# Overlap tuning in a raw-semaphore Perceiver block: one prologue rope tile moved from GpSimd to VectorE, softmax steps and late weight splits re-timed, hi/lo split matmuls reordered so the high parts start before the low parts are ready

A Trainium2 kernel in raw Bass, reviewed for correctness before it was run.

## The reference

~~~python
import numpy as np
import jax
import jax.numpy as jnp
def _softmax(x, axis=-1):
    return jax.nn.softmax(x, axis=axis)
def _gelu(x):
    return jax.nn.gelu(x, approximate=True)
def _silu(x):
    return jax.nn.silu(x)
def _sigmoid(x):
    return jax.nn.sigmoid(x)
def _layernorm(x, axis=-1, eps=1e-05):
    m = jnp.mean(x, axis=axis, keepdims=True)
    v = jnp.var(x, axis=axis, keepdims=True)
    return (x - m) / jnp.sqrt(v + eps)
def _scatter_add(tgt, idx, src, axis=0):
    return tgt.at[idx].add(src)
def _segment_sum(src, seg, n):
    return jax.ops.segment_sum(src, seg, n)
kernel_name = 'mk_perceiver_d1_seqx_r8_78c792'
def setup_inputs(seed: int=0):
    np.random.seed(seed)
    _w = jnp.asarray
    def _rec_inputs():
        import jax
        import jax.numpy as jnp
        _rk = jax.random.key(seed)
        x = -0.0003929 + 0.9999 * jax.random.normal(jax.random.fold_in(_rk, 1), (16, 64, 512), jnp.float32)
        _lenS = 64 - jax.random.randint(jax.random.fold_in(_rk, 7), (16,), 0, max(1, 64 // 4) + 1, jnp.int32)
        _lenS2 = 128 - jax.random.randint(jax.random.fold_in(_rk, 8), (16,), 0, max(1, 128 // 4) + 1, jnp.int32)
        _ctx_4096P = jax.random.normal(jax.random.fold_in(_rk, 11), (16, 16, 512), jnp.float32)
        _ctx_4096c = jax.random.dirichlet(jax.random.fold_in(_rk, 511), 0.3 * jnp.ones((16,), jnp.float32), (16, 128))
        _ctx_4096t = jnp.einsum('bsk,bkd->bsd', _ctx_4096c, _ctx_4096P)
        _ctx_4096t = _ctx_4096t * jax.lax.rsqrt(jnp.mean(jnp.square(_ctx_4096t)) + 1e-12) * 0.953939
        ctx_4096 = 2.81802e-05 + 1.00001 * (_ctx_4096t + 0.3 * jax.random.normal(jax.random.fold_in(_rk, 611), (16, 128, 512), jnp.float32))
        return (x, ctx_4096)
    x, ctx_4096 = _rec_inputs()
    def _L0_xattn_setup():
        import jax, jax.numpy as jnp
        import numpy as np
        EMB_DIM = 512
        NHEADS = 32
        KVHEADS = 8
        HEAD_DIM = 128
        ROPE_BASE = 10000.0
        def _rope(x):
            B, H, S, D = x.shape
            inv_freq = 1.0 / ROPE_BASE ** (jnp.arange(0, D, 2, dtype=jnp.float32) / D)
            ang = jnp.arange(S, dtype=jnp.float32)[:, None] * inv_freq[None, :]
            cos = jnp.concatenate([jnp.cos(ang), jnp.cos(ang)], axis=-1)
            sin = jnp.concatenate([jnp.sin(ang), jnp.sin(ang)], axis=-1)
            x1, x2 = (x[..., :D // 2], x[..., D // 2:])
            rot = jnp.concatenate([-x2, x1], axis=-1)
            return x * cos + rot * sin
        key = jax.random.key(seed)
        ks = jax.random.split(key, 7)
        B, S = (2, 256)
        std_qk = EMB_DIM ** (-0.5)
        std_vd = (1.0 / (EMB_DIM * NHEADS * HEAD_DIM) ** 0.5) ** 0.5
        return {'q': jax.random.normal(ks[0], (B, S, EMB_DIM), jnp.float32), 'k': jax.random.normal(ks[1], (B, S, EMB_DIM), jnp.float32), 'v': jax.random.normal(ks[2], (B, S, EMB_DIM), jnp.float32), 'Wq': jax.random.normal(ks[3], (NHEADS * HEAD_DIM, EMB_DIM), jnp.float32) * std_qk, 'Wk': jax.random.normal(ks[4], (KVHEADS * HEAD_DIM, EMB_DIM), jnp.float32) * std_qk, 'Wv': jax.random.normal(ks[5], (KVHEADS * HEAD_DIM, EMB_DIM), jnp.float32) * std_vd, 'Wd': jax.random.normal(ks[6], (EMB_DIM, NHEADS * HEAD_DIM), jnp.float32) * std_vd}
    _L0_xattn_all = _L0_xattn_setup()
    _L0_xattn_in = {k: v for k, v in _L0_xattn_all.items() if k in ('Wq', 'Wk', 'Wv', 'Wd')}
    del _L0_xattn_all
    def _L0_attn_setup():
        import jax, jax.numpy as jnp
        import numpy as np
        import math
        B, L, D, H = (32, 64, 512, 32)
        HD = D // H
        key = jax.random.key(seed)
        ks = jax.random.split(key, 9)
        s = 1.0 / math.sqrt(D)
        return {'x': jax.random.normal(ks[0], (B, L, D), jnp.float32), 'Wq': jax.random.normal(ks[1], (D, D), jnp.float32) * s, 'bq': jax.random.normal(ks[2], (D,), jnp.float32) * s, 'Wk': jax.random.normal(ks[3], (D, D), jnp.float32) * s, 'bk': jax.random.normal(ks[4], (D,), jnp.float32) * s, 'Wv': jax.random.normal(ks[5], (D, D), jnp.float32) * s, 'bv': jax.random.normal(ks[6], (D,), jnp.float32) * s, 'Wo': jax.random.normal(ks[7], (D, D), jnp.float32) * s, 'bo': jax.random.normal(ks[8], (D,), jnp.float32) * s}
    _L0_attn_all = _L0_attn_setup()
    _L0_attn_in = {k: v for k, v in _L0_attn_all.items() if k in ('Wq', 'bq', 'Wk', 'bk', 'Wv', 'bv', 'Wo', 'bo')}
    del _L0_attn_all
    def _L0_ffn_setup():
        import jax, jax.numpy as jnp
        import numpy as np
        MAX_THRESHOLD = 1.0 / 8.0
        SCALING = 32.0 / 16.0
        key = jax.random.key(seed)
        ks = jax.random.split(key, 8)
        B_, S, D, O, E, R = (4, 256, 512, 512, 8, 16)
        sd = 1.0 / np.sqrt(D)
        return {'x': jax.random.normal(ks[0], (B_, S, D), jnp.float32), 'W_base': jax.random.normal(ks[1], (O, D), jnp.float32) * sd, 'b_base': jax.random.normal(ks[2], (O,), jnp.float32) * 0.01, 'W_gate': jax.random.normal(ks[3], (E, D), jnp.float32) * sd, 'W_thr': jax.random.normal(ks[4], (1, D), jnp.float32) * sd, 'b_thr': jax.random.normal(ks[5], (1,), jnp.float32) * 0.01, 'A': jax.random.normal(ks[6], (E, R, D), jnp.float32) * sd, 'B': jax.random.normal(ks[7], (O,), jnp.float32)[None, :, None] * jnp.zeros((E, O, R), jnp.float32) + jax.random.normal(jax.random.fold_in(key, 7), (E, O, R), jnp.float32) * (1.0 / np.sqrt(R))}
    _L0_ffn_all = _L0_ffn_setup()
    _L0_ffn_in = {k: v for k, v in _L0_ffn_all.items() if k in ('W_base', 'b_base', 'W_gate', 'W_thr', 'b_thr', 'A', 'B')}
    del _L0_ffn_all
    return {'x': x, 'ctx_4096': ctx_4096, 'L0_xattn_Wq': _L0_xattn_in['Wq'], 'L0_xattn_Wk': _L0_xattn_in['Wk'], 'L0_xattn_Wv': _L0_xattn_in['Wv'], 'L0_xattn_Wd': _L0_xattn_in['Wd'], 'L0_attn_Wq': _L0_attn_in['Wq'], 'L0_attn_bq': _L0_attn_in['bq'], 'L0_attn_Wk': _L0_attn_in['Wk'], 'L0_attn_bk': _L0_attn_in['bk'], 'L0_attn_Wv': _L0_attn_in['Wv'], 'L0_attn_bv': _L0_attn_in['bv'], 'L0_attn_Wo': _L0_attn_in['Wo'], 'L0_attn_bo': _L0_attn_in['bo'], 'L0_ffn_W_base': _L0_ffn_in['W_base'], 'L0_ffn_b_base': _L0_ffn_in['b_base'], 'L0_ffn_W_gate': _L0_ffn_in['W_gate'], 'L0_ffn_W_thr': _L0_ffn_in['W_thr'], 'L0_ffn_b_thr': _L0_ffn_in['b_thr'], 'L0_ffn_A': _L0_ffn_in['A'], 'L0_ffn_B': _L0_ffn_in['B']}
def reference(x, ctx_4096, L0_xattn_Wq, L0_xattn_Wk, L0_xattn_Wv, L0_xattn_Wd, L0_attn_Wq, L0_attn_bq, L0_attn_Wk, L0_attn_bk, L0_attn_Wv, L0_attn_bv, L0_attn_Wo, L0_attn_bo, L0_ffn_W_base, L0_ffn_b_base, L0_ffn_W_gate, L0_ffn_W_thr, L0_ffn_b_thr, L0_ffn_A, L0_ffn_B):
    import jax
    import jax.numpy as jnp
    def _L0_xattn_ref(q, k, v, Wq, Wk, Wv, Wd):
        import jax, jax.numpy as jnp
        import numpy as np
        EMB_DIM = 512
        NHEADS = 32
        KVHEADS = 8
        HEAD_DIM = 128
        ROPE_BASE = 10000.0
        def _rope(x):
            B, H, S, D = x.shape
            inv_freq = 1.0 / ROPE_BASE ** (jnp.arange(0, D, 2, dtype=jnp.float32) / D)
            ang = jnp.arange(S, dtype=jnp.float32)[:, None] * inv_freq[None, :]
            cos = jnp.concatenate([jnp.cos(ang), jnp.cos(ang)], axis=-1)
            sin = jnp.concatenate([jnp.sin(ang), jnp.sin(ang)], axis=-1)
            x1, x2 = (x[..., :D // 2], x[..., D // 2:])
            rot = jnp.concatenate([-x2, x1], axis=-1)
            return x * cos + rot * sin
        B, Sq, _ = q.shape
        Skv = k.shape[1]
        queries = (q @ Wq.T).reshape(B, Sq, NHEADS, HEAD_DIM).transpose(0, 2, 1, 3)
        keys = (k @ Wk.T).reshape(B, Skv, KVHEADS, HEAD_DIM).transpose(0, 2, 1, 3)
        values = (v @ Wv.T).reshape(B, Skv, KVHEADS, HEAD_DIM).transpose(0, 2, 1, 3)
        queries = _rope(queries)
        keys = _rope(keys)
        exp = NHEADS // KVHEADS
        keys = jnp.repeat(keys, exp, axis=1)
        values = jnp.repeat(values, exp, axis=1)
        scale = HEAD_DIM ** (-0.5)
        scores = jnp.einsum('bhqd,bhkd->bhqk', queries, keys) * scale
        causal = jnp.tril(jnp.ones((Sq, Skv), dtype=bool))
        scores = jnp.where(causal[None, None], scores, jnp.finfo(scores.dtype).min)
        attn = jax.nn.softmax(scores, axis=-1)
        ctx = jnp.einsum('bhqk,bhkd->bhqd', attn, values)
        ctx = ctx.transpose(0, 2, 1, 3).reshape(B, Sq, NHEADS * HEAD_DIM)
        return ctx @ Wd.T
    def _L0_attn_ref(x, Wq, bq, Wk, bk, Wv, bv, Wo, bo):
        import jax, jax.numpy as jnp
        import numpy as np
        import math
        B, L, D, H = (32, 64, 512, 32)
        HD = D // H
        b, l, d = x.shape
        h, hd = (H, HD)
        q = (x @ Wq.T + bq).reshape(b, l, h, hd).transpose(0, 2, 1, 3)
        k = (x @ Wk.T + bk).reshape(b, l, h, hd).transpose(0, 2, 1, 3)
        v = (x @ Wv.T + bv).reshape(b, l, h, hd).transpose(0, 2, 1, 3)
        scores = jnp.einsum('bhqd,bhkd->bhqk', q, k) / math.sqrt(hd)
        causal = jnp.tril(jnp.ones((l, l), bool))
        scores = jnp.where(causal, scores, -jnp.inf)
        att = jax.nn.softmax(scores, axis=-1)
        out = jnp.einsum('bhqk,bhkd->bhqd', att, v)
        out = out.transpose(0, 2, 1, 3).reshape(b, l, d)
        return out @ Wo.T + bo
    def _L0_ffn_ref(x, W_base, b_base, W_gate, W_thr, b_thr, A, B):
        import jax, jax.numpy as jnp
        import numpy as np
        MAX_THRESHOLD = 1.0 / 8.0
        SCALING = 32.0 / 16.0
        base = jnp.einsum('bsd,od->bso', x, W_base) + b_base
        D = x.shape[-1]
        xf = x.reshape(-1, D)
        gate_logits = jax.nn.softmax(xf @ W_gate.T, axis=-1)
        thresholds = jax.nn.sigmoid(xf @ W_thr.T + b_thr) * MAX_THRESHOLD
        adapted = gate_logits - thresholds
        selected = (adapted >= 0).astype(x.dtype)
        weights = adapted * selected
        wsum = jnp.sum(weights, axis=-1, keepdims=True)
        wsum = jnp.where(wsum == 0, jnp.ones_like(wsum), wsum)
        weights = weights / wsum
        h = jnp.einsum('nd,erd->ner', xf, A)
        moe = jnp.einsum('ner,ne,eor->no', h, weights, B) * SCALING
        out = base + moe.reshape(base.shape)
        return out
    x = x + _L0_xattn_ref(_layernorm(x, axis=-1), ctx_4096, ctx_4096, L0_xattn_Wq, L0_xattn_Wk, L0_xattn_Wv, L0_xattn_Wd)
    x = x + _L0_attn_ref(_layernorm(x, axis=-1), L0_attn_Wq, L0_attn_bq, L0_attn_Wk, L0_attn_bk, L0_attn_Wv, L0_attn_bv, L0_attn_Wo, L0_attn_bo)
    x = x + _L0_ffn_ref(_layernorm(x, axis=-1), L0_ffn_W_base, L0_ffn_b_base, L0_ffn_W_gate, L0_ffn_W_thr, L0_ffn_b_thr, L0_ffn_A, L0_ffn_B)
    return x
_drawn_inputs = setup_inputs
def setup_inputs(seed=0):
    import zlib
    import numpy as np
    out = dict(_drawn_inputs(seed))
    spreads = {}
    factors = {'L0_attn_bq': 7.506, 'L0_attn_bk': 8.0, 'L0_ffn_b_base': 8.0}
    for name, (base, spread) in spreads.items():
        noise = np.random.default_rng([zlib.crc32(name.encode()), seed]).standard_normal(out[name].shape)
        drawn = base * np.exp(spread * noise) if base else spread * noise
        out[name] = jnp.asarray(drawn.astype(out[name].dtype))
    for name, factor in factors.items():
        out[name] = (out[name] * factor).astype(out[name].dtype)
    return out
~~~

## The kernel before

This version passed the check below.

Parts that the change does not touch are left out, as marked.

~~~python
from contextlib import ExitStack
import concourse.bass as bass
from concourse import mybir
F32 = mybir.dt.float32
F32R = mybir.dt.float32r
ALU = mybir.AluOpType
ACT = mybir.ActivationFunctionType
AXX = mybir.AxisListType.X
P = 128
B, S, D = 16, 64, 512
KT = D // P
TOK = B * S
NT = TOK // P
HALF = TOK // 2
HB = B // 2
DH = 128
NKV = 8
REP = 4
SH = 32
SD = D // SH
NE, NR = 8, 16
NG = NE + 1
EPS = 1e-5
NEG = -1.0e30
X_SCALE = float(DH) ** -0.5
S_SCALE = float(SD) ** -0.5
MAX_THR = 0.125
SCALING = 2.0
XT = 2 + REP
NU = 2 * NKV
XCH = 2
ST = 3
SCH = 4
NSU = 2 * KT
UNITS = [(0, 0), (1, 0), (0, 1), (1, 1), (2, 0), (3, 0), (2, 1), (3, 1)]
WARM_UP = 16
PIECE = 1024
C_ID, C_COS, C_SIN, C_MASK, C_PAR = 0, 128, 192, 256, 320
NCONST = 322
def build(nc, x, ctxT, w_x, w_s, w_o, w_b, w_ag, w_eb, consts, bias_cols, bias_rows, b_thr, out):
    es = ExitStack()
    with es:
        def sem(name):
            return es.enter_context(nc.semaphore(name))
        def sb(stack, name, shape, dt=F32):
            return stack.enter_context(nc.sbuf_tensor(name, shape, dt))
        X = sb(es, "X", [P, NT, D])
# ... lines 48 to 126 left out
        def pb(name):
            return es.enter_context(nc.psum_tensor(name, [P, 2, 512], F32))
# ... lines 129 to 192 left out
        W_X = 5 * NKV
        WL_X = 3 * NKV
# ... lines 195 to 197 left out
        PD_X = PD_LN2A + 4
        PD_LN2 = PD_X + 4
        PA_X = XT * NU
        N_SM = XCH * NU
        N_SS = SCH * NSU
# ... lines 203 to 208 left out
        N_SELF = len(late)
# ... lines 210 to 212 left out
        LATE_AT = {4: 1, 5: 4, 6: 8, 7: 10, 8: 16, 9: 20}
        BIAS_AT = (6, 7, 11, 12, 14, 15, 18, 19)
        OUT_AT = N_SS - 6
        OUT_SHARE = 6
# ... lines 217 to 236 left out
        def _(sp):
# ... lines 238 to 245 left out
            load_x(0)
            sp.dma_start(cst[:, :], consts).then_inc(s_const, 16)
            load_x(1)
            sp.dma_start(raw[1][:, :], w_x[0, :, 1, :]).then_inc(s_w[1], 16)
# ... lines 250 to 257 left out
            def stream(g, last):
                srcs = [(g, 3), (g, 4)] + ([] if last else [(g + 1, 0), (g + 1, 1), (g + 1, 2)])
                for i, (gg, j) in enumerate(srcs):
# ... lines 261 to 264 left out
                    else:
                        sp.wait_ge(wlo, 3 * g + (3 if i < 2 else 4))
                    sp.dma_start(raw[b][:, :], src).then_inc(s_w[b], 16)
            with sp.Fori(0, NKV - 1) as g:
# ... lines 269 to 278 left out
            for i in range(4):
                late_load(i)
            sp.wait_ge(pj_dve, PD_X)
            sp.dma_start(brow_o[:, :], bias_rows[0]).then_inc(s_row, 16)
            for i in range(4, N_SELF):
                late_load(i)
            sp.wait_ge(proj, PA_X + ST * NSU)
            sp.dma_start(wag[:, :, :], w_ag).then_inc(s_row2, 16)
            sp.dma_start(brow_b[:, :], bias_rows[1]).then_inc(s_row2, 16)
# ... lines 288 to 294 left out
        def _(pool):
            pool.memset(pt[0][:, 0:640].bitcast(F32), 0.0).then_inc(warm_set, 1)
            pool.memset(mhalf[:, :], -0.5).then_inc(mh_set, 1)
            def split_out(v):
                t, h = UNITS[v]
                pool.wait_ge(o_hi, v + 1)
                pool.tensor_tensor(al[:, t, h * HALF:(h + 1) * HALF], ot[v % 2][:, :],
                                   ah[:, t, h * HALF:(h + 1) * HALF].bitcast(F32),
                                   ALU.subtract).then_inc(o_lo, 1)
            def split_lo(n, hi, lo, src):
                pool.wait_ge(whi, n + 1)
# ... lines 306 to 315 left out
            ln_pow(0)
            def rope_tile(u, h, idx):
                par = (h + idx) % 2
                pj_n = XT * u + (1 if idx == 0 else 2 + idx)
                pool.wait_ge(pj_act, pj_n)
                pool.tensor_tensor(sw[par][:, :].rearrange("p (b s) -> p b s", s=S),
                                   sw[par][:, :].rearrange("p (b s) -> p b s", s=S),
                                   rep(cst[:, C_SIN:C_SIN + S], HB), ALU.mult).then_inc(sin_done, 1)
                pool.wait_ge(sin_done, 5 * u + idx + 1)
                o = kr[h][:, :, :] if idx == 0 else qr[h][:, :, idx - 1, :]
                pool.tensor_tensor(o, t1[par][:, :].rearrange("p (b s) -> p b s", s=S),
                                   sw[par][:, :].rearrange("p (b s) -> p b s", s=S),
                                   ALU.add).then_inc(rope, 1)
            def subtract_max(n, c):
                pool.wait_ge(maxed, n + 1)
                s3 = sm4[c][:, :].rearrange("p (n s) -> p n s", s=S)
                pool.tensor_tensor(s3, s3, per_group(mx[:, c, :], 8), ALU.subtract).then_inc(subbed, 1)
            def normalise(n, c):
                pool.wait_ge(recd, n + 1)
                s3 = sm4[c][:, :].rearrange("p (n s) -> p n s", s=S)
                pool.tensor_tensor(s3, s3, per_group(rz[:, c, :], 8), ALU.mult).then_inc(normed, 1)
            split_x(1, 1, 1)
            rope_tile(0, 0, 0)
            split_x(2, 2, 0)
            ln_pow(1)
            for idx in range(1, 5):
                rope_tile(0, 0, idx)
            def phase(u, h, g, nxt):
                subtract_max(2 * u, 0)
                subtract_max(2 * u + 1, 1)
                normalise(2 * u, 0)
                normalise(2 * u + 1, 1)
                rope_tile(u + 1, 1 - h, 0)
                rope_tile(u + 1, 1 - h, 1)
                rope_tile(u + 1, 1 - h, 2)
                rope_tile(u + 1, 1 - h, 3)
                if h == 0 and nxt == "loop":
                    split_x(5 * g + 5, 0, 1)
                rope_tile(u + 1, 1 - h, 4)
                if h == 0 and nxt == "loop":
                    split_x(5 * g + 6, 1, 0)
                    split_x(5 * g + 7, 2, 1)
            with pool.Fori(0, NKV - 1) as g:
                phase(2 * g, 0, g, "loop")
                phase(2 * g + 1, 1, g, "loop")
            phase(NU - 2, 0, NKV - 1, "last")
            def late_lo(i):
                split_lo(W_X + i, late[i][1], late[i][2], late_raw(i))
            late_lo(0)
            subtract_max(N_SM - 2, 0)
            late_lo(1)
            subtract_max(N_SM - 1, 1)
            normalise(N_SM - 2, 0)
            ln_pow(2)
            normalise(N_SM - 1, 1)
            pool.wait_ge(scored, N_SM)
            pool.memset(kb[0][:, :, :, :], 0.0).then_inc(zeroed, 1)
            pool.memset(vc[0][:, :, :, :], 0.0).then_inc(zeroed, 1)
            late_lo(2)
            pool.wait_ge(pv_t, N_SM)
            pool.memset(kb[1][:, :, :, :], 0.0).then_inc(zeroed, 1)
            subtract_max(N_SM, 0)
            subtract_max(N_SM + 1, 1)
            late_lo(3)
            normalise(N_SM, 0)
            normalise(N_SM + 1, 1)
            pool.wait_ge(pj_dve, PD_X)
            pool.memset(vc[1][:, :, :, :], 0.0).then_inc(zeroed, 1)
            ln_pow(3)
            for n in range(N_SS):
                v, c = n // SCH, n % SCH
# ... lines 387 to 393 left out
                if n in BIAS_AT:
                    i = BIAS_AT.index(n)
                    if i == 0:
                        pool.wait_ge(s_row, 16)
                        pool.wait_ge(ln_xn, 2 * NT)
                    pool.tensor_tensor(X[:, i, :], X[:, i, :], brow_o[:, :], ALU.add).then_inc(xbo, 1)
                if v and c == (1 if v == NSU - 2 else 2):
                    split_out(v - 1)
# ... lines 402 to 407 left out
            for i in range(NT):
                pool.wait_ge(ln_xn, 2 * NT + i + 1)
                pool.tensor_tensor(X[:, i, :], X[:, i, :], brow_b[:, :], ALU.add).then_inc(xbo, 1)
        @block.scalar
        def _(act):
            def hi(src, dst, s):
                act.activation(dst, src, ACT.Copy).then_inc(s, 1)
            def split_x(j, b, w_n):
# ... lines 416 to 418 left out
                else:
                    hi(raw[b][:, :], wdh[:, 2 * (j - 3):2 * (j - 3) + 2].rearrange("p k c -> p (k c)"), whi)
            def ln_hi_tile(n, also=None):
                i = n % NT
                act.wait_ge(ln_t, n + 1)
# ... lines 424 to 433 left out
            ctx_hi(0, range(KT))
            def swap_halves(u, h, idx, first):
                par = (h + idx) % 2
                act.wait_ge(t1_done, 5 * u + idx + 1)
                if not (first and idx < 2):
                    act.wait_ge(rope, 5 * u + idx - 1)
                bank = (1 + idx) % 2 if idx else 0
                src = pj[:, bank, :]
                act.activation(sw[par][0:64, :], src[64:128, :], ACT.Copy)
                act.activation(sw[par][64:128, :], src[0:64, :], ACT.Copy).then_inc(pj_act, 1)
            def copy_v(u):
                act.wait_ge(proj, XT * u + 2)
                act.activation(vt[:, :, :, :], pj[:, 1, :].rearrange("p (b s) -> p b s", s=S).unsqueeze(2)
                               .to_broadcast([P, HB, 2, S]), ACT.Copy).then_inc(pj_act, 1)
            def v_hi(u, h):
                act.wait_ge(tp_t, 3 * u + 1)
# ... lines 450 to 484 left out
            def phase(u, h, g, nxt):
# ... lines 486 to 492 left out
                if h == 0:
                    act.wait_ge(pj_dve, PD_LN1 + 8 * g)
                    split_x(3, 1, 2 + 3 * g)
                    split_x(4, 0, 3 + 2 * g)
# ... lines 497 to 515 left out
            def k_tile(v):
                t, h = UNITS[v]
                act.wait_ge(proj, PA_X + ST * v + 1)
                src = pj[:, (ST * v) % 2, :].rearrange("p (b s) -> p b s", s=S)
                for j in range(4):
                    r = slice(32 * j, 32 * j + 32)
                    last = act.activation(kb[v % 2][r, :, j, :], src[r], ACT.Identity, bias=bcol[r, 1, t:t + 1])
                last.then_inc(pj_act, 1)
            def q_tile(v):
                t, h = UNITS[v]
                act.wait_ge(proj, PA_X + ST * v + 2)
                src = pj[:, (ST * v + 1) % 2, :].rearrange("p (b s) -> p b s", s=S)
                for par in range(2):
                    last = act.activation(qm[v % 2][:, :, par, :], src, ACT.Identity,
                                          bias=bqm[:, par, t:t + 1], scale=cst[:, C_PAR + par:C_PAR + par + 1])
                last.then_inc(pj_act, 1)
            def v_tile(v):
                t = v // 2
                act.wait_ge(proj, PA_X + ST * v + 3)
                act.activation(vts[:, :], pj[:, (ST * v + 2) % 2, :], ACT.Copy).then_inc(pj_act, 1)
            def pt_copy(n):
                act.wait_ge(pt_t, n + 1)
# ... lines 538 to 545 left out
            for par in range(2):
                act.activation(bqm[:, par, :], bcol[:, 0, :], ACT.Copy,
                               scale=cst[:, C_PAR + par:C_PAR + par + 1]).then_inc(bq_done, 1)
            u = NU - 1
            exp(2 * u, 0, X_SCALE)
# ... lines 551 to 560 left out
            late_hi(2)
            v_tile(0)
            c_hi(u, 1)
            late_hi(3)
            exp(N_SM, 0, S_SCALE)
            exp(N_SM + 1, 1, S_SCALE)
            act.wait_ge(zeroed, 3)
            k_tile(1)
            q_tile(1)
            for n in range(NT + 4, 2 * NT):
                ln_hi_tile(n)
            v_tile(1)
            for n in range(N_SS):
                v, c = n // SCH, n % SCH
                pt_copy(n)
                if n + 2 < N_SS:
                    exp(N_SM + n + 2, (n + 2) % 4, S_SCALE)
                for i, at in LATE_AT.items():
                    if at == n:
                        late_hi(i)
                if c == 1 and v:
                    out_hi(v - 1)
                if c == 1 and 0 < v < NSU - 1:
                    v_tile(v + 1)
                elif c >= 2 and v + 2 < NSU:
                    (k_tile if c == 2 else q_tile)(v + 2)
                if n >= N_SS - 2:
                    late_hi(N_SELF + n - N_SS + 2)
            out_hi(NSU - 1)
            for n in range(2 * NT, 3 * NT):
                ln_hi_tile(n, xf)
                if n == 2 * NT + 3:
                    late_hi(len(late) - 1)
            act.wait_ge(gate, 3)
            act.activation(ge[:, :, :], ge[:, :, :], ACT.Exp)
            act.activation(gt[:, :], gt[:, :], ACT.Exp, scale=-1.0).then_inc(gexp, 1)
            for i in range(2):
# ... lines 598 to 600 left out
        def _(dve):
# ... lines 602 to 612 left out
            def ln_eps(grp):
                dve.wait_ge(dve_seq, seq[0])
                c = slice(4 * grp, 4 * grp + 4)
                dve.tensor_scalar(veps[:, c], mv[:, c, 1], EPS, None, ALU.add).then_inc(ln_var, 1)
            def ln_apply(n):
                i = n % NT
                if i % 4 == 0:
                    dve.wait_ge(ln_rstd, n // 4 + 1)
                if n >= 4:
                    dve.wait_ge(ln_t, n - 1 if n in (6, 7) else n - 3)
                if n == 2 * NT:
                    dve.wait_ge(pt_t, N_SS)
                dve.tensor_scalar(ln_tmp(n), X[:, i, :], mv[:, i, 0:1], rstd[:, i:i + 1],
                                  ALU.subtract, ALU.mult).then_inc(ln_xn, 1)
            def ln_lo(n):
                i = n % NT
                dve.wait_ge(ln_hi, n + 1)
                dve.tensor_tensor(xl[:, :, i * P:(i + 1) * P], ln_bank(n).rearrange("p (k t) -> p k t", k=KT),
                                  xh[:, :, i * P:(i + 1) * P].bitcast(F32),
                                  ALU.subtract).then_inc(pj_dve if n < 2 * NT else ln3_lo, 1)
            def ln_half(first):
                ln_apply(first)
# ... lines 635 to 637 left out
                ln_lo(first + 3)
            def rope_cos(u, h, idx, first):
                par = (h + idx) % 2
                tile = 0 if idx == 0 else 1 + idx
                dve.wait_ge(proj, XT * u + tile + 1)
                if not (first and idx < 2):
                    dve.wait_ge(rope, 5 * u + idx - 1)
                bank = tile % 2
                dve.tensor_tensor(t1[par][:, :].rearrange("p (b s) -> p b s", s=S),
                                  pj[:, bank, :].rearrange("p (b s) -> p b s", s=S),
                                  rep(cst[:, C_COS:C_COS + S], HB), ALU.mult).then_inc(t1_done, 1)
            def mask_max(n, c):
                s3 = sm4[c][:, :].rearrange("p (n s) -> p n s", s=S)
                dve.wait_ge(scored, n + 1)
                dve.tensor_tensor(s3, sc[:, c % 2, :].rearrange("p (n s) -> p n s", s=S), mask3,
                                  ALU.add).then_inc(masked, 1)
                dve.wait_ge(masked, n + 1)
                dve.tensor_reduce(mx[:, c, :], s3, AXX, ALU.max).then_inc(maxed, 1)
            def sum_rec(n, c):
                dve.wait_ge(exped, n + 1)
                dve.tensor_reduce(zs[:, c, :], sm4[c][:, :].rearrange("p (n s) -> p n s", s=S), AXX,
                                  ALU.add).then_inc(summed, 1)
                dve.wait_ge(summed, n + 1)
                dve.reciprocal(rz[:, c, :], zs[:, c, :]).then_inc(recd, 1)
# ... lines 662 to 688 left out
            def out_add(u, h, i):
                dve.wait_ge(outp, 4 * u + i + 1)
                dve.tensor_tensor(X[:, 4 * h + i, :], X[:, 4 * h + i, :], pj[:, i % 2, :],
                                  ALU.add).then_inc(pj_dve, 1)
            def stats_half(half):
                for i in range(4 * half, 4 * half + 4):
# ... lines 695 to 713 left out
            for n in range(4):
                ln_apply(n)
            for n in range(4):
                ln_lo(n)
            stats_half(1)
            rope_cos(0, 0, 1, True)
            ln_apply(4)
            ln_apply(5)
            rope_cos(0, 0, 2, True)
            ln_apply(6)
            ln_apply(7)
            ln_lo(4)
            ln_lo(5)
            rope_cos(0, 0, 3, True)
            ctx_lo(1, (0, 1))
            ln_lo(6)
            ln_lo(7)
            rope_cos(0, 0, 4, True)
            ctx_lo(1, (2, 3))
            v_lo(0, 0)
            def phase(u, h, g, nxt):
                mask_max(2 * u, 0)
                mask_max(2 * u + 1, 1)
                sum_rec(2 * u, 0)
                rope_cos(u + 1, 1 - h, 0, False)
                sum_rec(2 * u + 1, 1)
                p_lo(u, 0)
                rope_cos(u + 1, 1 - h, 1, False)
                p_lo(u, 1)
                rope_cos(u + 1, 1 - h, 2, False)
                if h == 0:
                    wd_split(g, 0)
                    wd_split(g, 1)
                c_lo(u, 0)
                rope_cos(u + 1, 1 - h, 3, False)
                rope_cos(u + 1, 1 - h, 4, False)
                v_lo(u + 1, 1 - h)
                if nxt == "loop":
                    out_add(u, h, 0)
                    c_lo(u, 1)
                    for i in range(1, 4):
                        out_add(u, h, i)
                else:
                    c_lo(u, 1)
                    for i in range(4):
                        if i >= 2:
                            mask_max(2 * u + i, i - 2)
                        if i == 3:
                            sum_rec(2 * u + 2, 0)
                        out_add(u, h, i)
                        dve.wait_ge(pj_dve, PD_LN1 + 4 * u + i + 1)
                        ln_stats(i)
                    ln_eps(0)
            with dve.Fori(0, NKV - 1) as g:
                phase(2 * g, 0, g, "loop")
                phase(2 * g + 1, 1, g, "loop")
            phase(NU - 2, 0, NKV - 1, "last")
            def vc_copy(v):
                h = v % 2
                dve.wait_ge(vt_t, v + 1)
                src = tp[:, 0, :].rearrange("p (b t j d) -> p b t j d", b=4, t=2, j=2)
                dst = vc[h][:, :, :, :].rearrange("p (b o) t c -> p b o t c", o=2)
                for j in range(2):
                    for odd in range(2):
                        last = dve.tensor_copy(dst[64 * j:64 * j + 64, :, odd, :, 32 * j:32 * j + 32],
                                               src[64 * odd:64 * odd + 64, :, :, j, :])
                last.then_inc(vc_done, 1)
            def select_out(n):
# ... lines 782 to 788 left out
                dve.tensor_scalar(o3, src[:, :, 0, :], cst[:, C_PAR:C_PAR + 1], bcol[:, 2, t:t + 1],
                                  ALU.mult, ALU.add).then_inc(ssel1, 1)
                dve.wait_ge(ssel1, n + 1)
                if c == 0 and v >= 2:
                    dve.wait_ge(o_lo, v - 1)
                dve.scalar_tensor_tensor(ot[v % 2][:, c * P:(c + 1) * P].rearrange("p (b q) -> p b q", q=S),
                                         src[:, :, 1, :], cst[:, C_PAR + 1:C_PAR + 2], o3,
                                         ALU.mult, ALU.add).then_inc(ssel, 1)
            u = NU - 1
            sum_rec(2 * u + 1, 1)
# ... lines 799 to 810 left out
            for i in range(4):
                dve.wait_ge(outp, 4 * u + i + 1)
                dve.tensor_tensor(X[:, 4 + i, :], X[:, 4 + i, :], pj[:, (i + 1) % 2, :], ALU.add).then_inc(pj_dve, 1)
                dve.wait_ge(pj_dve, PD_LN2A + i + 1)
                ln_stats(4 + i)
                if i < 2:
# ... lines 817 to 821 left out
            def out_add_s(i):
                dve.wait_ge(outp, 4 * NU + i + 1)
                dve.wait_ge(xbo, i + 1)
                dve.tensor_tensor(X[:, i, :], X[:, i, :], pj[:, i % 2, :], ALU.add).then_inc(pj_dve, 1)
                dve.wait_ge(pj_dve, PD_LN2 + i + 1)
                ln_stats(i)
            for n in range(N_SS):
# ... lines 829 to 873 left out
            dve.wait_ge(s_cols, 32)
            dve.tensor_scalar(gt[:, :], hg[:, :, P + NE], bthr[:, 0:1], None, ALU.add).then_inc(gate, 1)
            dve.wait_ge(gexp, 1)
            link(dve.tensor_reduce(gz[:, :], ge[:, :, :], AXX, ALU.add))
# ... lines 878 to 887 left out
            link(dve.reciprocal(gs[:, :], gs[:, :]))
            link(dve.tensor_scalar(gs[:, :], gs[:, :], SCALING, None, ALU.mult))
            link(dve.tensor_tensor(gw[:, :, :], gw[:, :, :], per_e(gs[:, :]), ALU.mult))
            for i in range(NT):
                dve.tensor_tensor(hw[:, i, :].rearrange("p (e r) -> p e r", r=NR),
                                  hg[:, i, 0:P].rearrange("p (e r) -> p e r", r=NR),
                                  gw[:, i, :].unsqueeze(2).to_broadcast([P, NE, NR]),
                                  ALU.mult).then_inc(hw_done, 1)
            for i in range(2):
                dve.wait_ge(hw_hi, i + 1)
                dve.tensor_tensor(htl[:, i * 512:(i + 1) * 512], sc[:, i, :],
                                  hth[:, i * 512:(i + 1) * 512].bitcast(F32), ALU.subtract).then_inc(hw_lo, 1)
            for i in range(NT):
                dve.wait_ge(fin_t, i + 1)
                dve.wait_ge(xbo, NT + i + 1)
                dve.tensor_tensor(X[:, i, :], X[:, i, :], fin_bank(i), ALU.add).then_inc(fin, 1)
        @block.tensor
        def _(pe):
            def three(o, pairs, ready=None):
                n = 3 * len(pairs)
                m = 0
                for (wh, wl), (mh, ml) in pairs:
                    if ready is not None:
                        pe.wait_ge(ready, m // 3 + 1)
                    for w, r in ((wh, mh), (wh, ml), (wl, mh)):
                        last = pe.matmul(o, w, r, start=(m == 0), stop=(m == n - 1))
                        m += 1
                return last
            def ln_tile(n):
                pe.wait_ge(ln_xn, n + 1)
                for k in range(KT):
                    last = pe.transpose(ln_bank(n)[:, k * P:(k + 1) * P], ln_tmp(n)[:, k * P:(k + 1) * P], ident)
                last.then_inc(ln_t, 1)
            def proj_x(u, h, tile, ready=None):
                piece, col = (0, tile) if tile < 2 else (1 + (tile - 2) // 2, tile % 2)
                tok = slice(h * HALF, (h + 1) * HALF)
                a, b = (ah, al) if tile < 2 else (xh, xl)
                c = slice(col * P, (col + 1) * P)
                three(pj[:, tile % 2, :],
                      [((wqh[:, piece, k, c], wql[:, piece, k, c]), (a[:, k, tok], b[:, k, tok]))
                       for k in range(KT)], ready).then_inc(proj, 1)
            def v_transposes(u, h):
                pe.wait_ge(pj_act, XT * u + 2)
                for b in range(HB):
                    last = pe.transpose(tp[:, b // 4, (b % 4) * P:(b % 4 + 1) * P],
                                        vt[:, b, :, :], ident)
                last.then_inc(tp_t, 1)
            def scores_x(u, h, c):
                for b in range(4):
                    bb = 4 * c + b
                    for hp in range(2):
                        last = pe.matmul(sc[:, c, (2 * b + hp) * S:(2 * b + hp + 1) * S],
                                         qr[h][:, bb, 2 * hp:2 * hp + 2, :], kr[h][:, bb, :],
                                         start=True, stop=True)
                last.then_inc(scored, 1)
            def p_transposes(u, c):
                for b in range(4):
                    last = pe.transpose(tp[:, c, b * P:(b + 1) * P], sm[c][:, b * P:(b + 1) * P], ident)
                last.then_inc(tp_t, 1)
# ... lines 947 to 953 left out
            def out_x(u, i, bank=0):
                tok = slice(i * P, (i + 1) * P)
                three(pj[:, (i + bank) % 2, :], [((ch[:, r, tok], cl[:, r, tok]), (wdh[:, r, :], wdl[:, r, :]))
                                        for r in range(REP)]).then_inc(outp, 1)
            def ln1(n):
                if n >= 4:
                    pe.wait_ge(pj_dve, n - 3)
                ln_tile(n)
            pe.wait_ge(warm_set, 1)
            for _ in range(WARM_UP):
                pe.matmul(pv[:, 0, :], pt[0][:, 0:P], pt[0][:, P:640], start=True, stop=True)
            pe.wait_ge(wlo, 1)
            proj_x(0, 0, 0, clo)
            proj_x(0, 0, 1)
            pe.wait_ge(s_const, 16)
            for n in range(4):
                ln1(n)
            for tile in range(2, XT):
                if tile == 2:
                    pe.wait_ge(pj_dve, 4)
                if tile in (2, 4):
                    pe.wait_ge(wlo, 1 + tile // 2)
                pe.wait_ge(pj_act, tile - 1)
                proj_x(0, 0, tile)
                if tile in (3, 4):
                    ln1(2 * tile - 2)
                    ln1(2 * tile - 1)
            v_transposes(0, 0)
            pe.wait_ge(pj_dve, NT)
            def phase(u, h, g, nxt):
                n = u + 1
                def project(tile):
                    if tile < 2:
                        pe.wait_ge(pj_act, XT * u + 5 + tile)
                        pe.wait_ge(pj_dve, PD_LN1 + 4 * u - 1 + tile)
                    else:
                        pe.wait_ge(pj_act, XT * n + tile - 1)
                    if h == 0 and tile == 0:
                        pe.wait_ge(clo, 2 * KT)
                    if h == 1 and tile in (0, 2, 4):
                        pe.wait_ge(wlo, 3 * (g + 1) + 1 + tile // 2)
                    proj_x(n, 1 - h, tile)
                pe.wait_ge(rope, 5 * u + 5)
                scores_x(u, h, 0)
                scores_x(u, h, 1)
# ... lines 999 to 1015 left out
                for i in range(4):
                    if i % 2 == 0:
                        pe.wait_ge(pv_lo, 2 * u + i // 2 + 1)
                    if i < 2:
                        pe.wait_ge(pj_act, XT * n + 5 + i)
                    pe.wait_ge(pj_dve, PD_LN1 + 4 * u + i - 1)
                    out_x(u, i)
                    if nxt == "last" and i in (1, 2):
                        if i == 1:
                            pe.wait_ge(rope, 5 * n + 5)
                        scores_x(n, 1, i - 1)
            with pe.Fori(0, NKV - 1) as g:
                phase(2 * g, 0, g, "loop")
                phase(2 * g + 1, 1, g, "loop")
            phase(NU - 2, 0, NKV - 1, "last")
            def proj_s(v, tile, first=0, end=3 * KT):
                t, h = UNITS[v]
                k = ST * v + tile
                c = (slice(0, P), slice(256, 384), slice(P, 256))[tile]
                tok = slice(h * HALF, (h + 1) * HALF)
                if first == 0:
                    proj_s_free(k, t, h, tile)
                for m in range(first, end):
                    i, part = m // 3, m % 3
                    last = pe.matmul(pj[:, k % 2, :], ws[t][:, part // 2, i, c], (xl if part == 1 else xh)[:, i, tok],
                                     start=(m == 0), stop=(m == 3 * KT - 1))
                if end == 3 * KT:
                    last.then_inc(proj, 1)
            def proj_s_free(k, t, h, tile):
                if k == 0:
                    pe.wait_ge(pj_dve, PD_LN2A)
                elif k in (ST, ST + 1):
                    pe.wait_ge(pj_dve, PD_X - 1 + k - ST)
                elif k == 2 * ST:
                    pe.wait_ge(pj_dve, PD_LN2)
                if k >= 2:
                    pe.wait_ge(pj_act, PA_X + k - 1)
                if h == 0:
                    pe.wait_ge(wlo, WL_X + 2 * t + (2 if tile == 1 else 1))
            def proj_s_share(v, c):
                tiles = ([(v + 1, 2)] if 0 < v < NSU - 1 else []) + ([(v + 2, 0), (v + 2, 1)] if v + 2 < NSU else [])
                cuts = {3: (0, 9, 18, 27, 36), 2: (0, 0, 8, 16, 24), 1: (0, 6, 12, 12, 12), 0: (0,) * 5}[len(tiles)]
                for i, (n, tile) in enumerate(tiles):
                    first, end = (min(max(cuts[c + j] - 3 * KT * i, 0), 3 * KT) for j in range(2))
                    if first < end:
                        proj_s(n, tile, first, end)
            def v_transposes_s(v):
                pe.wait_ge(pj_act, PA_X + ST * v + 3)
                if v:
                    pe.wait_ge(pt_done, SCH * (v - 1) + 3)
# ... lines 1066 to 1068 left out
            def scores_s(n):
                v, c = n // SCH, n % SCH
                h = v % 2
                if c == 0:
                    pe.wait_ge(pj_act, PA_X + ST * v + 2)
                if n >= 2:
                    pe.wait_ge(masked, N_SM + n - 1)
                for b in range(2):
                    bb = 2 * c + b
# ... lines 1078 to 1080 left out
            def p_transposes_s(n):
                pe.wait_ge(normed, N_SM + n + 1)
                if n == 0:
                    pe.wait_ge(vc_done, 1)
# ... lines 1085 to 1104 left out
            def ln2(i):
                if i < 2:
                    pe.wait_ge(pj_act, PA_X - 1 + i)
                    pe.wait_ge(pj_dve, PD_14 - 1 + i)
                elif i == 2:
                    pe.wait_ge(masked, N_SM)
                elif i == 6:
                    pe.wait_ge(masked, N_SM + 2)
                ln_tile(NT + i)
            def p_x(c):
# ... lines 1115 to 1133 left out
            v_transposes_s(0)
            pe.wait_ge(pj_act, PA_X + ST)
            for i in range(4):
                if i % 2 == 0:
                    pe.wait_ge(pv_lo, 2 * u + i // 2 + 1)
                if i >= 2:
                    pe.wait_ge(pj_dve, PD_LN2A + i - 1)
                if i == 2:
                    scores_s(2)
                out_x(u, i, 1)
            proj_s(1, 0)
            proj_s(1, 1)
            for i in range(4, 8):
                ln2(i)
            proj_s(1, 2)
            def ln3(i):
                if i == 0:
                    pe.wait_ge(masked, N_SM + N_SS)
                elif i >= 4:
                    pe.wait_ge(ln3_lo, i - 1)
                ln_tile(2 * NT + i)
            def out_s(i, first=0, end=3 * KT):
                if first == 0:
                    out_s_free(i)
                tok = slice(i * P, (i + 1) * P)
                for m in range(first, end):
                    k, part = m // 3, m % 3
                    last = pe.matmul(pj[:, i % 2, :], (al if part == 2 else ah)[:, k, tok],
                                     (wol if part == 1 else woh)[:, k, :], start=(m == 0), stop=(m == 3 * KT - 1))
                if end == 3 * KT:
                    last.then_inc(outp, 1)
            def out_s_free(i):
                if i == 0:
                    pe.wait_ge(wlo, WL_X + N_SELF)
                    pe.wait_ge(o_lo, NSU - 2)
                if i == 4:
                    pe.wait_ge(o_lo, NSU)
                if i < 2:
                    pe.wait_ge(pj_act, PA_X + ST * NSU - 1 + i)
                else:
                    pe.wait_ge(pj_dve, PD_LN2 + i - 1)
            for n in range(N_SS):
                v, c = n // SCH, n % SCH
                p_transposes_s(n)
                proj_s_share(v, c)
                if n == 0:
                    pe.wait_ge(pj_dve, PD_LN2)
                if n + 3 < N_SS:
                    scores_s(n + 3)
                if n >= OUT_AT:
                    m = OUT_SHARE * (n - OUT_AT)
                    out_s(m // (3 * KT), m % (3 * KT), m % (3 * KT) + OUT_SHARE)
                pv_s(n)
                if c == 2 and v + 1 < NSU:
                    v_transposes_s(v + 1)
            def hidden(i):
                if i == 0:
                    pe.wait_ge(s_row2, 32)
                if i in (0, 2):
                    pe.wait_ge(ln3_lo, 1 + i // 2)
                pe.wait_ge(ln_hi, 2 * NT + i + 1)
                if i % 2 == 0 and i >= 4:
                    pe.wait_ge(hg_c, i // 2 - 1)
# ... lines 1197 to 1201 left out
            def base(i):
                pe.wait_ge(wlo, WL_X + len(late))
                if i < 2:
                    pe.wait_ge(pj_dve, PD_LN2 + 7 + i)
                elif i < 4:
                    pe.wait_ge(ssel, N_SS)
# ... lines 1208 to 1218 left out
            def moe(i):
# ... lines 1220 to 1223 left out
                pe.matmul(fin_bank(i), hth[:, tok], wel[:, :], start=False, stop=False)
                pe.matmul(fin_bank(i), htl[:, tok], weh[:, :], start=False, stop=True).then_inc(fin_t, 1)
            out_s(3)
            out_s(4)
# ... lines 1228 to 1259 left out
def kernel(x, ctx_4096, L0_xattn_Wq, L0_xattn_Wk, L0_xattn_Wv, L0_xattn_Wd, L0_attn_Wq, L0_attn_bq,
# ... lines 1261 to 1309 left out
    args = [nc.dram_tensor(n, a.shape, mybir.dt.from_np(a.dtype), kind="ExternalInput").ap()
            for n, a in arrays.items()]
    out = nc.dram_tensor("out", (P, NT, D), F32, kind="ExternalOutput").ap()
# ... lines 1313 to 1316 left out
~~~

## The change

The change shortens several stalls without altering the arithmetic. VectorE takes the last rope tile of the prologue, so the first scores do not queue behind GpSimd. At the cross-to-self handover the first softmax chunk is summed before the second is masked and normalised before the second's maximum is subtracted, and late weight pieces are rounded one step earlier. Three projections (the first query tile, the first self-attention tile and output tile 4) run every product of the high activation part first, and wait for the low part only for the last four matmuls.

~~~diff
--- before.py
+++ after.py
@@ -337,9 +337,9 @@
             split_x(1, 1, 1)
             rope_tile(0, 0, 0)
             split_x(2, 2, 0)
             ln_pow(1)
-            for idx in range(1, 5):
+            for idx in range(1, 4):
                 rope_tile(0, 0, idx)
             def phase(u, h, g, nxt):
                 subtract_max(2 * u, 0)
                 subtract_max(2 * u + 1, 1)
@@ -363,10 +363,10 @@
                 split_lo(W_X + i, late[i][1], late[i][2], late_raw(i))
             late_lo(0)
             subtract_max(N_SM - 2, 0)
             late_lo(1)
+            normalise(N_SM - 2, 0)
             subtract_max(N_SM - 1, 1)
-            normalise(N_SM - 2, 0)
             ln_pow(2)
             normalise(N_SM - 1, 1)
             pool.wait_ge(scored, N_SM)
             pool.memset(kb[0][:, :, :, :], 0.0).then_inc(zeroed, 1)
@@ -575,9 +575,9 @@
                 pt_copy(n)
                 if n + 2 < N_SS:
                     exp(N_SM + n + 2, (n + 2) % 4, S_SCALE)
                 for i, at in LATE_AT.items():
-                    if at == n:
+                    if at == n + 1:
                         late_hi(i)
                 if c == 1 and v:
                     out_hi(v - 1)
                 if c == 1 and 0 < v < NSU - 1:
@@ -728,8 +728,16 @@
             ctx_lo(1, (0, 1))
             ln_lo(6)
             ln_lo(7)
             rope_cos(0, 0, 4, True)
+            s3 = sw[0][:, :].rearrange("p (b s) -> p b s", s=S)
+            dve.wait_ge(pj_act, XT)
+            dve.wait_ge(sin_done, 4)
+            dve.tensor_tensor(s3, s3, rep(cst[:, C_SIN:C_SIN + S], HB), ALU.mult).then_inc(sin_done, 1)
+            dve.wait_ge(sin_done, 5)
+            dve.wait_ge(rope, 4)
+            dve.tensor_tensor(qr[0][:, :, REP - 1, :], t1[0][:, :].rearrange("p (b s) -> p b s", s=S), s3,
+                              ALU.add).then_inc(rope, 1)
             ctx_lo(1, (2, 3))
             v_lo(0, 0)
             def phase(u, h, g, nxt):
                 mask_max(2 * u, 0)
@@ -755,12 +763,12 @@
                         out_add(u, h, i)
                 else:
                     c_lo(u, 1)
                     for i in range(4):
+                        if i == 3:
+                            sum_rec(2 * u + 2, 0)
                         if i >= 2:
                             mask_max(2 * u + i, i - 2)
-                        if i == 3:
-                            sum_rec(2 * u + 2, 0)
                         out_add(u, h, i)
                         dve.wait_ge(pj_dve, PD_LN1 + 4 * u + i + 1)
                         ln_stats(i)
                     ln_eps(0)
@@ -902,11 +910,21 @@
                 dve.wait_ge(xbo, NT + i + 1)
                 dve.tensor_tensor(X[:, i, :], X[:, i, :], fin_bank(i), ALU.add).then_inc(fin, 1)
         @block.tensor
         def _(pe):
-            def three(o, pairs, ready=None):
+            def three(o, pairs, ready=None, lo_ready=None):
                 n = 3 * len(pairs)
                 m = 0
+                if lo_ready is not None:
+                    for (wh, wl), (mh, _) in pairs:
+                        for w in (wh, wl):
+                            pe.matmul(o, w, mh, start=(m == 0), stop=False)
+                            m += 1
+                    pe.wait_ge(*lo_ready)
+                    for (wh, _), (_, ml) in pairs:
+                        last = pe.matmul(o, wh, ml, start=False, stop=(m == n - 1))
+                        m += 1
+                    return last
                 for (wh, wl), (mh, ml) in pairs:
                     if ready is not None:
                         pe.wait_ge(ready, m // 3 + 1)
                     for w, r in ((wh, mh), (wh, ml), (wl, mh)):
@@ -917,16 +935,16 @@
                 pe.wait_ge(ln_xn, n + 1)
                 for k in range(KT):
                     last = pe.transpose(ln_bank(n)[:, k * P:(k + 1) * P], ln_tmp(n)[:, k * P:(k + 1) * P], ident)
                 last.then_inc(ln_t, 1)
-            def proj_x(u, h, tile, ready=None):
+            def proj_x(u, h, tile, ready=None, lo_ready=None):
                 piece, col = (0, tile) if tile < 2 else (1 + (tile - 2) // 2, tile % 2)
                 tok = slice(h * HALF, (h + 1) * HALF)
                 a, b = (ah, al) if tile < 2 else (xh, xl)
                 c = slice(col * P, (col + 1) * P)
                 three(pj[:, tile % 2, :],
                       [((wqh[:, piece, k, c], wql[:, piece, k, c]), (a[:, k, tok], b[:, k, tok]))
-                       for k in range(KT)], ready).then_inc(proj, 1)
+                       for k in range(KT)], ready, lo_ready).then_inc(proj, 1)
             def v_transposes(u, h):
                 pe.wait_ge(pj_act, XT * u + 2)
                 for b in range(HB):
                     last = pe.transpose(tp[:, b // 4, (b % 4) * P:(b % 4 + 1) * P],
@@ -969,13 +987,13 @@
             for n in range(4):
                 ln1(n)
             for tile in range(2, XT):
                 if tile == 2:
-                    pe.wait_ge(pj_dve, 4)
+                    pe.wait_ge(ln_hi, 4)
                 if tile in (2, 4):
                     pe.wait_ge(wlo, 1 + tile // 2)
                 pe.wait_ge(pj_act, tile - 1)
-                proj_x(0, 0, tile)
+                proj_x(0, 0, tile, None, (pj_dve, 4) if tile == 2 else None)
                 if tile in (3, 4):
                     ln1(2 * tile - 2)
                     ln1(2 * tile - 1)
             v_transposes(0, 0)
@@ -1036,15 +1054,20 @@
                 if first == 0:
                     proj_s_free(k, t, h, tile)
                 for m in range(first, end):
                     i, part = m // 3, m % 3
+                    if k == 0:
+                        i, part = (m // 2, m % 2 * 2) if m < 2 * KT else (m - 2 * KT, 1)
+                        if m == 2 * KT:
+                            pe.wait_ge(pj_dve, PD_LN2A)
                     last = pe.matmul(pj[:, k % 2, :], ws[t][:, part // 2, i, c], (xl if part == 1 else xh)[:, i, tok],
                                      start=(m == 0), stop=(m == 3 * KT - 1))
                 if end == 3 * KT:
                     last.then_inc(proj, 1)
             def proj_s_free(k, t, h, tile):
                 if k == 0:
-                    pe.wait_ge(pj_dve, PD_LN2A)
+                    pe.wait_ge(ln_hi, NT + 4)
+                    pe.wait_ge(pj_dve, PD_14 + 1)
                 elif k in (ST, ST + 1):
                     pe.wait_ge(pj_dve, PD_X - 1 + k - ST)
                 elif k == 2 * ST:
                     pe.wait_ge(pj_dve, PD_LN2)
@@ -1157,8 +1180,12 @@
                     out_s_free(i)
                 tok = slice(i * P, (i + 1) * P)
                 for m in range(first, end):
                     k, part = m // 3, m % 3
+                    if i == 4:
+                        k, part = (m // 2, m % 2) if m < 2 * KT else (m - 2 * KT, 2)
+                        if m == 2 * KT:
+                            pe.wait_ge(o_lo, NSU)
                     last = pe.matmul(pj[:, i % 2, :], (al if part == 2 else ah)[:, k, tok],
                                      (wol if part == 1 else woh)[:, k, :], start=(m == 0), stop=(m == 3 * KT - 1))
                 if end == 3 * KT:
                     last.then_inc(outp, 1)
@@ -1166,9 +1193,9 @@
                 if i == 0:
                     pe.wait_ge(wlo, WL_X + N_SELF)
                     pe.wait_ge(o_lo, NSU - 2)
                 if i == 4:
-                    pe.wait_ge(o_lo, NSU)
+                    pe.wait_ge(o_hi, NSU)
                 if i < 2:
                     pe.wait_ge(pj_act, PA_X + ST * NSU - 1 + i)
                 else:
                     pe.wait_ge(pj_dve, PD_LN2 + i - 1)
~~~

## The check

The check is the build for the chip, then a run in the instruction-level simulator with its race detector on. The run must end, and the outputs must be finite and agree with the reference within bounds. The ways it can end:

A. it passes
B. a data race: two accesses to the same memory (SBUF, PSUM or DRAM) that nothing orders, a PSUM bank conflict among them
C. a semaphore race: a wait that different increments can meet, or an increment or clear that is not ordered with a wait and can change what the wait sees
D. deadlock or hang: instructions wait on each other for ever, whether the build finds the cycle, the simulator stops, or the run times out
E. NaN or inf turns up in an output or on the way
F. wrong values: finite, but they differ from the reference by more than the check allows
G. a read of memory that was never written or still holds another tile's data, or an access out of bounds
H. the build refuses the kernel: no space, an operand or instruction that the hardware rules do not allow, or a check of the builder such as low-precision accumulation
I. the chip stops the program with an error

## The review, before the run

**Rope tile on VectorE (least trusted: `sin_done` and `rope` now have two producers).**
- Operands: for idx 4, h 0, `par` is 0, so `sw[0]` and `t1[0]` are right. `pj_n` is 2+4 = 6 = `XT`, and `qr[0][:, :, REP - 1, :]` is head 3.
- Data: `t1[0]` comes from `rope_cos(0, 0, 4, True)` on the same engine. ACT's swap waits `t1_done` 5 before giving `pj_act` 6, and VectorE waits for that, so the read after write is closed. The in-place multiply is fenced by `dve.wait_ge(sin_done, 5)`.
- Counts: GpSimd gives 4 + 4 increments. VectorE waits `sin_done` 4 and `rope` 4 before adding the fifth of each, so waits for 1 to 4 can only be met by GpSimd.
- Could GpSimd's sixth increment arrive before VectorE's fifth? `rope_tile(1, 1, 0)` needs `pj_act` 7, hence `t1_done` 6, hence VectorE past `mask_max(0, 0)`. That needs `scored` 1, and PE issues it only after `rope` 5. The order is forced, and each unit still totals five.
- Reuse: for unit 1, idx 1, both `rope_cos` and `swap_halves` wait `rope` 5 before rewriting `t1[0]` and `sw[0]`. Idx 0 uses parity 1, last used by idx 3, and waits `rope` 4.
- Deadlock: the swap for idx 4 needs `t1_done` 5 and `rope` 3, both available before VectorE blocks. The delayed `ctx_lo(1, (2, 3))` is needed by PE only at `clo` 8, after the first scores.

**Softmax reorder at the handover.** `sum_rec(2u+2, 0)` with u = 14 is chunk 30 = `N_SM - 2`. It needs `exped` 31, `subbed` 31 and `maxed` 31, all fed by `mask_max` at i = 2. GpSimd's `normalise(30)` needs `recd` 31 and nothing from chunk 31. Only then do both engines take chunk 31. `late_lo(1)` preceded `normalise(30)` before as well. The order within `subbed` and within `normed` is unchanged, and the two chunks use separate `sm4`, `mx` and `rz` slices.

**`three` with `lo_ready`.** n = 12: eight matmuls use `mh`, then four use `ml`. Start is at m = 0 and stop at m = 11. `ln_hi` 4 covers `xh` for tiles 0 to 3, the whole of half 0; `pj_dve` 4 covers `xl`. `wlo` 2 covers both weight parts. Bank 0 is still freed by `pj_act` 1, which follows `t1_done` 1. The first four LN1 transposes cannot use `pj`, because ACT's reads of tiles 0 and 1 there are not ordered before PE issues them.

**`proj_s`, k = 0.** m 0–7 gives parts 0 and 2, m 8–11 gives part 1: each of the twelve products appears once. By the waits in `ln2`, LN2 tile 0 sits in `pj` bank 0 and tile 1 in bank 1. `ln_hi` NT+4 closes ACT's read of bank 0. `PD_14 + 1` closes VectorE's, being `ln_lo(NT)`, the first `pj_dve` increment after the unit-14 adds. The `PD_LN2A` wait at m = 8 still precedes k = 1 in bank 1.

**`out_s(4)`.** m 0–7 uses `ah` with `woh` and `wol`; m 8–11 uses `al` with `woh`. `o_hi` 8 covers `ah`; `o_lo` 8 is waited at m = 8, so tiles 5 to 7 inherit it. Bank 0 still needs `PD_LN2 + 3`.

**Late splits one step earlier.** New steps are 0, 3, 7, 9, 15 and 19; every `at` is at least 1, so none is lost. Piece 4 is loaded only after SP waits `PD_X`, and `pt_copy(0)` follows all cross-attention work on PE. `ws[0]` is last read at n = 5 and `ws[1]` at n = 9. Sharing with `ws[1]` would already have raced at the old step 8 for piece 6. The storage declarations are not shown, so this rests partly on inference. Each load waits on earlier low splits, besides SP's own waits for `PD_X` and `proj`, and no cycle appears.

**Numerics.** Only the fp32 summation order changes. Shapes and dtypes match the GpSimd form.

Chances: A 86%, B 5%, C 3%, D 3%, E 0.5%, F 1%, G 0.5%, H 0.5%, I 0.5%.

Forecast: A

## The result

The version passed the check.

## Which parts matter

Each of these was run through the same check:

- the change without its part at lines 579 to 732 (from `if at == n:`) of the kernel before: deadlocked ("DeadlockException: Deadlock detected! / simulate(): machine quiescent with 44 timeline(s) still parked — deadlock: /   core 0 I-1336: parked on SemWait { wait: SyncWait { sync_type: semaphore, id: 138, ant_name: Some("scored"), wait_mode: sem_ge_reg, wait_value: None, wait_reg: Some("DVE_tmp_1333") }, receive_overhead_ns: 7 }")
- the change without its part at lines 1046 to 1170 (from `pe.wait_ge(pj_dve, PD_LN2A)`) of the kernel before: passed the check

## Why

**Rope tile on VectorE.** The prologue owes five `rope` increments before the first scores. GpSimd now gives four: one from `rope_tile(0, 0, 0)` and three from `for idx in range(1, 4):`. The block after `rope_cos(0, 0, 4, True)` on VectorE gives the fifth.

The left-out run over lines 579 to 732 removed that block and also restored `if at == n:`. It deadlocked. Code order explains it:

- PE's first act in `phase` is `pe.wait_ge(rope, 5 * u + 5)`, ahead of `scores_x`.
- VectorE's `phase` opens with `mask_max(2 * u, 0)`, which waits on `scored`.
- GpSimd's `phase` opens with `subtract_max(2 * u, 0)`, which waits on `maxed`. Its next `rope_tile` stands further down.

On the first trip g = 0, so u = 0 and PE needs 5 while `rope` stands at 4. VectorE waits for PE, PE waits for a fifth increment, and GpSimd waits for VectorE's `maxed`. The message shows VectorE parked on `scored` with a register wait (`sem_ge_reg`), which fits the looped `mask_max`. It prints no trip. The restored `late_hi` steps come after the cross-attention loop, so they cannot cause this wait.

**Two producers on `sin_done` and `rope`.** GpSimd waits for its own multiply with `pool.wait_ge(sin_done, 5 * u + idx + 1)`. VectorE adds its increment only after `dve.wait_ge(sin_done, 4)`. Without that line, VectorE's increment could stand in for GpSimd's fourth and release its add early (not run). `dve.wait_ge(rope, 4)` likewise puts VectorE's `rope` increment after GpSimd's four.

**Data of the moved tile.** `dve.wait_ge(pj_act, XT)` orders the read of `sw[0]` after both of ACT's copies, since the last swap brings `pj_act` to 6. `dve.wait_ge(sin_done, 5)` orders the in-place multiply before the add. The Trainium skill's page "VectorE: DVE Perf Modes" reports stale same-engine reads after writes on trn2 when no semaphore stands between, so this wait is needed (not run without it).

**Split matmuls.** With KT = 4, the new order covers m = 0 to 7 with the high activation part and m = 8 to 11 with the low part. Each group keeps twelve products, one start and one stop. For the prologue tile, `pe.wait_ge(ln_hi, 4)` guards `xh`, and `pe.wait_ge(*lo_ready)` with `(pj_dve, 4)` guards `xl`. For `out_s(4)`, `o_hi` at NSU guards `ah`, and `o_lo` at NSU is waited at m = 8. Dropping the second wait would let the last four matmuls read `xl` or `al` before it is written (not run).

The left-out run over lines 1046 to 1170 put back the single early waits in `proj_s_free` and `out_s_free` and the old order in `out_s`. The new order of `proj_s` at k = 0 stayed in. It passed, so the earlier starts there are not needed for correctness. The full version passed with the weaker waits too, race detector on.

**Bank reuse at k = 0.** This group starts in `pj` bank 0 after `ln_hi` NT + 4 and `pj_dve` PD_14 + 1. The definitions of `ln_bank` and `PD_14` are in lines left out, so the exact meaning of that count is inferred. The pass supports it.

**Handover softmax.** `sum_rec(2 * u + 2, 0)` at u = 14 is chunk 30, and its inputs come from the `mask_max` at i = 2. Moving it before the mask of chunk 31 adds no dependence on 31.

**Not settled.** No run isolates the handover reorder, the `n + 1` shift of `late_hi`, or the prologue's `lo_ready`; they are covered by the full pass and by the passing run over lines 1046 to 1170, which kept them all. No run drops one new wait by itself, and no timing is shown.

## On a chip

The pass gives no chip run and no timing, so whether the moved rope tile saves time is open: the Trainium skill's page "SBUF — State Buffer" says a VectorE instruction with two SBUF inputs contends with a GpSimd instruction that reads SBUF. Both rope operations have two SBUF inputs, by the code; whether they meet GpSimd's reads in practice is not shown.

## The review in hindsight

The forecast was right. The deciding step was counting both shared semaphores across their two producers: "GpSimd gives 4 + 4 increments", with VectorE adding the fifth of each. It then asked whether GpSimd's sixth could overtake VectorE's fifth and closed that through `scored` and PE's wait for `rope` 5. That is the same dependence the left-out run broke when the fifth increment was gone.

The `proj_s` and `out_s` steps were checked by listing which products fall in m 0–7 and m 8–11, which accounts for every product. The late-split point was the weakest. It argued partly that sharing "would already have raced at the old step 8", which uses the earlier pass as evidence for a different timing. The review said that this rested partly on inference, and the missing declarations could not be read.

## What to carry to other kernels

When work moves from one engine to another, recount every semaphore the old engine raised: the run without the replacement block hung because one of five `rope` increments had no producer. Where two engines then raise one counter, look for a wait that holds the second producer back until the first has given all its counts for that round, and for what keeps the first's next count behind the second's. When a split accumulation starts before part of its operands is ready, check that each product still occurs once and that the wait for the late operand stands before its first use.
